# A change to a kernel

A Trainium2 kernel in raw Bass. Each change is traced through the code before it is run; then its result is given, and at the end why.

## The inputs

The reference program's inputs, by name, type and shape:

~~~text
L0_attn_x: float32 [2, 1024, 128]
L0_attn_w_down_q: float32 [64, 128]
L0_attn_w_down_kv: float32 [64, 128]
L0_attn_w_up_q: float32 [1024, 64]
L0_attn_w_up_k: float32 [1024, 64]
L0_attn_w_up_v: float32 [1024, 64]
L0_attn_w_out: float32 [128, 1024]
L0_attn_ln_scale: float32 [128]
L0_attn_ln_bias: float32 [128]
L0_ffn_gate_w: float32 [128, 8]
L0_ffn_gate_b: float32 [8]
L0_ffn_w1: float32 [8, 128, 512]
L0_ffn_b1: float32 [8, 512]
L0_ffn_w2: float32 [8, 512, 128]
L0_ffn_b2: float32 [8, 128]
L0_c: float32 [2, 128]
L0_wmod: float32 [128, 768]
~~~

## The kernel

This version passes the check below. Parts that the changes do not touch are left out, as marked.

~~~python
from contextlib import ExitStack
import numpy as np
import concourse.bass as bass
from concourse import mybir
ALU = mybir.AluOpType
ACT = mybir.ActivationFunctionType
AX = mybir.AxisListType
F32 = mybir.dt.float32
F32R = mybir.dt.float32r
I32 = mybir.dt.int32
P = 128
B, S, D = 2, 1024, 128
H, DH, LAT = 16, 64, 64
NT = B * S // P
TB = S // P
HP = H // 2
NPAIR = B * HP
HALF = 512
QUART = 256
NSTEP = 2 * TB
NGRP = NSTEP // 2
NMAX = 2 * TB
# ... lines 23 to 34 stand in the diff
WIDE_UNITS = [(1, 0), (0, 0), (1, 1), (0, 1)]
def ge(eng, sem, value):
    if value > 0:
        eng.wait_ge(sem, value)
def build(nc, t, out):
    ctx = ExitStack()
    with ctx:
        def sb(name, shape, dt=F32):
            return ctx.enter_context(nc.sbuf_tensor(name, shape, dt))
        def pb(name, shape=(P, HALF), dt=F32):
# ... lines 45 to 53 stand in the diff
        ck = sb("ck", [P, B * S], F32R)
        c_all = sb("c_all", [P, NT, LAT])
        ident = sb("ident", [P, P])
        ones = sb("ones", [P, 64])
        wmod_sb = sb("wmod_sb", [P, 6 * D])
        wd_sb = sb("wd_sb", [P, 2, 2 * LAT])
        c_col = sb("c_col", [P, B])
        c_e = sb("c_e", [P, 3, B])
        c_rep = sb("c_rep", [P, B, P])
        mod = sb("mod", [P, B, 6, D])
        lns = sb("lns", [P, 2])
        bst = sb("bst", [P, NT, 6])
        mv = sb("mv", [P, NT, 2])
# ... lines 67 to 86 left out
        k_hi = sb("k_hi", [P, 3, S], F32R)
        k_lo = sb("k_lo", [P, 3, S], F32R)
        hi_of, lo_of = (q_hi, k_hi), (q_lo, k_lo)
        one_row = sb("one_row", [P, P], F32R)
        neg_row = sb("neg_row", [P, 2, S], F32R)
        probs = sb("probs", [P, 4, 2, HALF])
        mx = sb("mx", [P, 2, 2, TB])
        nm = sb("nm", [P, 2, 2, 4], F32R)
        den = sb("den", [P, HALF])
        denc = sb("denc", [P, 2, 2, 4])
        rc = sb("rc", [P, 2, 2, 4])
        rc_col = sb("rc_col", [P, 2, 8])
        head_row = sb("head_row", [P, 2])
# ... lines 100 to 106 stand in the diff
        xs_dram = [nc.dram_tensor(f"xs_dram{b}", [NSL * P, ROW], F32, kind="Internal").ap() for b in range(B)]
        flat = lambda a: a.rearrange("p a n -> p (a n)")
        p_flat = probs[:].rearrange("p s h n -> p (s h n)")
        wuv_sb = w_first[0:64, 0:H * LAT].rearrange("p (h l) -> p h l", h=H)
        wo_sb = p_flat[0:64, 0:H * D].rearrange("p (h d) -> p h d", h=H)
        g_tmp, g_abs = [probs[:, 2 + n, 0, :].rearrange("p (b m d) -> p b m d", b=B, m=2) for n in range(2)]
# ... lines 113 to 134 stand in the diff
        rev = sb("rev", [P, E])
        thr = sb("thr", [P, TB])
        tix = sb("tix", [P, NSL])
# ... lines 138 to 140 left out
        cmp3 = sb("cmp3", [P, E, NSL])
        tcount = sb("tcount", [P, NSL])
        slot = sb("slot", [P, NT], I32)
        token = sb("token", [P, B * NSL], I32)
        eid = sb("eid", [P, B * NSL], I32)
        ps_s = pb("ps_s", (P, 4, HALF))
        ps_m = pb("ps_m", (P, 2, HALF))
        ps_o = pb("ps_o")
        ps_x = pb("ps_x")
        signals = {
# ... lines 151 to 204 left out
            "out_product": "half a pair's share of the output (tensor)",
# ... lines 206 to 211 left out
            "norm2": "second block input: batch 0's (gpsimd), then batch 1's by halves (vector)",
            "norm2_T": "half of it transposed (tensor)",
            "norm2_features": "and in SBUF (scalar)",
            "logit_product": "a batch's logits (tensor)",
            "logits": "biased, less their maximum (vector)",
            "logit_exp": "their exponentials (scalar)",
            "counts": "running counts of the experts' tokens (vector)",
            "counts_before": "summed over partitions (tensor)",
            "weighted": "a batch's tokens times their score (vector)",
            "slots": "first a batch's slots, then its tiles' experts (vector)",
            "slots_T": "a tile of slots transposed (tensor)",
            "slots_in": "and in SBUF (scalar, then vector)",
            "hidden_product": "a tile's hidden layer (tensor)",
# ... lines 225 to 234 stand in the diff
            sem(n) for n in ("c_in", "wmod_in", "lns_in", "down_in", "rot_in", "vo_in", "gatew_in")]
        x_in = [sem(f"x_in{b}") for b in range(B)]
        up_in = sem("up_in")
# ... lines 238 to 248 stand in the diff
            return NSTEP * p + st + 1
        def n_add(p, st):
# ... lines 251 to 254 left out
        def n_part(p, half):
            return 2 * p + half + 1
# ... lines 257 to 272 left out
        def unit_columns(q, u):
            if q < 2:
                w, half = WIDE_UNITS[u]
                return w, slice(half * HALF, (half + 1) * HALF)
# ... lines 277 to 284 left out
            return n_unit(q, max(need))
        def max_tile(n):
# ... lines 287 to 293 stand in the diff
        V_BANK = [ps_m[:, 0, :], ps_m[:, 0, :]]
        U_BANKS = [(ps_s[:, 0, :], ps_s[:, 1, :]), (ps_s[:, 2, :], ps_s[:, 3, :]), (ps_m[:, 0, :], ps_m[:, 1, :]), (ps_o[:], ps_x[:])]
        def unit_banks(q, u):
            return U_BANKS[u] if q < 2 else (ps_x[:, 0:QUART], ps_x[:, QUART:HALF])
        last_banks = [(ps_m[:, 0, :], ps_x[:]), (ps_x[:], ps_m[:, 1, :])]
        logit_bank = [ps_x[:], ps_m[:, 0, :]]
        count_bank = [ps_x[:], ps_m[:, 1, :]]
        def max_banks(q, n):
            return ps_s[:, 2 * (n % 2):2 * (n % 2) + 2, :] if q == 0 else ps_m[:]
        @block.tensor
        def _(pe):
            pe.wait_ge(s["cond_wide"], 1)
            pe.wait_ge(wmod_in, 16)
            for b in range(B):
                for n in range(2):
                    nc.tensor.matmul(ps_s[:, 2 * b + n, 0:3 * D], c_rep[:, b, :], wmod_sb[:, n * 3 * D:(n + 1) * 3 * D],
                                     start=True, stop=True).then_inc(s["mod_product"], 1)
            def folded():
                pe.wait_ge(vo_in, 32)
                for n, bank in enumerate((ps_m[:, 1, :], ps_o[:])):
# ... lines 314 to 369 left out
            def score(p, st):
# ... lines 371 to 378 left out
                if 0 < p < LAST and st in (11, 15):
                    pe.wait_ge(s["out_added"], n_part(p - 1, st == 15))
                if p == LAST and st == 13:
                    pe.wait_ge(s["out_added"], n_part(p - 1, 0))
# ... lines 383 to 424 left out
            def last_outputs(half):
                pe.wait_ge(s["sums_copied"], n_part(LAST, half))
                if half == 0:
                    pe.wait_ge(s["inverses"], n_den(LAST, 0))
                pe.wait_ge(s["out_added"], n_part(LAST, half) - 1)
# ... lines 430 to 434 left out
                ins.then_inc(s["out_product"], 1)
            def outputs(p, half, bank):
                pe.wait_ge(s["divided"], n_part(p, half))
                if p % HP == 0 and half == 0:
                    pe.wait_ge(s["g_gated"], p // HP + 1)
# ... lines 440 to 442 left out
                ins.then_inc(s["out_product"], 1)
# ... lines 444 to 492 left out
            def counts_before(b):
# ... lines 494 to 496 left out
                nc.tensor.matmul(count_bank[b][:, E:2 * E], ones_sq[:], last_tile, start=True, stop=True).then_inc(s["counts_before"], 1)
            for p in range(NPAIR):
                for g in range(NGRP):
# ... lines 500 to 535 left out
                    elif p > 0:
                        if g in (0, 4, 6):
                            pe.wait_ge(s["probs"], n_step(p, 2 * g + 1))
                        if g == 0:
                            denominators(p - 1, ps_s[:, 2, :])
                        if g == 4:
                            outputs(p - 1, 0, ps_s[:, 3, :])
                        if g == 6:
                            outputs(p - 1, 1, ps_s[:, 3, :])
            pe.wait_ge(s["probs"], NSTEP * NPAIR)
            den_steps(NSTEP - 2)
            pv(LAST, NSTEP - 2)
# ... lines 548 to 558 stand in the diff
                    pe.wait_ge(s["slots"], 2 * (k // (NA * GS)) + 2)
                    pe.wait_ge(weights_in, 16 * E)
                expert[k] = pe.value_load(eid[0:1, k:k + 1], min_val=0, max_val=E - 1)
                pe.wait_ge(s["slots_in"], k + 1)
                pe.wait_ge(expert_in[i], 16 * (k // (2 * GS) + 1))
                ge(pe, s["hidden"], k - 1)
                for c in range(4):
                    ins = nc.tensor.matmul(ps_s[:, i % 2, c * P:(c + 1) * P], w1_sb[i][:, c * P:(c + 1) * P], xT[i % 2],
                                           start=True, stop=True)
# ... lines 568 to 579 stand in the diff
            for k in range(NG * GS):
                up_e(k % (2 * GS), k)
                if k == T_LOG:
                    logits(1)
                if k + 1 < NG * GS and k + 1 != NA * GS:
                    slots_T((k + 1) % (2 * GS), k + 1)
                if k and k != NA * GS:
                    down_e((k - 1) % (2 * GS), k - 1)
                if k == NA * GS - 1:
                    down_e(k % (2 * GS), k)
                    slots_T((k + 1) % (2 * GS), k + 1)
                if k in T_FEAT:
# ... lines 592 to 596 left out
        def _(act):
            act.wait_ge(c_in, 16)
            nc.scalar.activation(c_e[:, 0, :], c_col[:], ACT.Exp, scale=-1.0).then_inc(s["cond_exp"], 1)
# ... lines 600 to 604 left out
            for n in range(4):
                act.wait_ge(s["mod_product"], n + 1)
                dst = mod[:, n // 2, 3 * (n % 2):3 * (n % 2) + 3, :].rearrange("p a d -> p (a d)")
                nc.scalar.copy(dst, ps_s[:, n, 0:3 * D]).then_inc(s["mod_copied"], 1)
            def normalised(dst, src, n):
                act.wait_ge(s["inv_ready"], n + 1)
                for k in range(TB, NT):
                    ins = nc.scalar.activation(dst[:, k, :], src[:, k, :], ACT.Identity, bias=shift[:, k - TB:k - TB + 1],
                                               scale=sd[:, 0, k:k + 1])
# ... lines 614 to 617 left out
            def folded_out():
                for n, bank in enumerate((ps_m[:, 1, :], ps_o[:])):
                    act.wait_ge(s["g_product"], n + 1)
                    nc.scalar.copy(g_raw[:, n * HALF:(n + 1) * HALF], bank).then_inc(s["g_copied"], 1)
            def features(g):
# ... lines 623 to 625 left out
                nc.scalar.activation(hT[:, g * HALF:(g + 1) * HALF], T_BANK[g], ACT.Identity,
                                     bias=lns[:, 1:2], scale=lns[:, 0:1]).then_inc(s["features"], 1)
            def latent_upper(n):
# ... lines 629 to 631 left out
                nc.scalar.copy((cq, ck)[w][:, c:c + HALF], C_BANK[n]).then_inc(s["latent_hi"], 1)
                if n >= 4:
                    nc.scalar.copy(latent_raw[n - 4], C_BANK[n][64:128, :]).then_inc(s["latent_copied"], 1)
            def values_out(b):
                act.wait_ge(s["value_product"], b + 1)
                nc.scalar.copy(c_all[:, TB * b:TB * b + TB, :].rearrange("p a l -> p (a l)"), V_BANK[b]).then_inc(s["values"], 1)
            def upper(q, u):
# ... lines 639 to 642 left out
                nc.scalar.copy(hi_of[w][:, q % 3, c], unit_banks(q, u)[0]).then_inc(s["upper"], 1)
            def expo(p, st):
# ... lines 645 to 650 left out
                nc.scalar.activation(probs[:, st % 4, :, :], ps_s[:, 2 * (st % 2):2 * (st % 2) + 2, :], ACT.Exp,
                                     scale=SCALE).then_inc(s["probs"], 1)
            def o_out(p, half):
                act.wait_ge(s["sums"], NSTEP * p + TB * half + TB)
                ge(act, s["out_product"], n_part(p, half) - (2 if half else 4))
                nc.scalar.copy(ou[:, buf(p, half), :], ps_o[:]).then_inc(s["sums_copied"], 1)
            def den_out(p, bank, half=0):
# ... lines 658 to 660 left out
                nc.scalar.copy(den[:], bank).then_inc(s["den_read"], 1)
# ... lines 662 to 665 left out
            def up_copy(u):
# ... lines 667 to 669 left out
                nc.scalar.copy(turn_b[u], swapped).then_inc(s["up_copied"], 1)
            def upper_1(u):
                w, c = unit_columns(1, u)
                act.wait_ge(s["pool_rotated"], u + 1)
                nc.scalar.copy(hi_of[w][:, 1, c], turn_a[u]).then_inc(s["pool_upper"], 1)
            root(3)
            normalised(h0, x_sb, 0).then_inc(s["norm1"], 1)
# ... lines 677 to 697 left out
            def h2_rows(tiles):
                act.wait_ge(s["inv2_ready"], 1)
                for k in tiles:
                    ins = nc.scalar.activation(h2[:, k, :], x_sb[:, k, :], ACT.Identity, bias=shift[:, k:k + 1],
                                               scale=sd[:, 0, k:k + 1])
                ins.then_inc(s["norm2_rows"], 1)
            def h2T_out(b, g):
                act.wait_ge(s["norm2_T"], 2 * b + g + 1)
                nc.scalar.copy(h2T[:, g * HALF:(g + 1) * HALF], ps_m[:, g, :] if b else ps_x[:]).then_inc(s["norm2_features"], 1)
# ... lines 707 to 733 left out
            def hidden(i, k):
                act.wait_ge(s["hidden_product"], k + 1)
                ge(act, s["y_product"], k - 1)
                for c in range(4):
                    ins = nc.scalar.activation(hid[i % 2][:, c * P:(c + 1) * P], ps_s[:, i % 2, c * P:(c + 1) * P], ACT.Relu,
                                               bias=b1_sb[i][:, c:c + 1])
                ins.then_inc(s["hidden"], 1)
            def slots_out(i, k):
                act.wait_ge(s["slots_T"], k + 1)
                ge(act, s["hidden_product"], k - 1)
# ... lines 744 to 750 stand in the diff
                    slots_out((k + 1) % (2 * GS), k + 1)
                hidden(k % (2 * GS), k)
                if 0 < k <= T_DVE:
                    y_out((k - 1) % (2 * GS), k - 1)
                if k in T_FEAT:
                    h2T_out(1, T_FEAT.index(k))
                if k == T_LOG:
                    exp_logits(1)
            for k in range(NA * GS, NG * GS):
                hidden(k % (2 * GS), k)
        @block.gpsimd
        def _(pool):
            V = nc.gpsimd
            V.memset(ident[:], 0.0).then_inc(s["pool_step"], 1)
            pool.wait_ge(s["pool_step"], 1)
            V.affine_select(out=ident[:], in_=ident[:], compare_op=ALU.not_equal, fill=1.0, base=0,
                            pattern=[[-1, P]], channel_multiplier=1).then_inc(s["tables"], 1)
            V.memset(ones_sq[:], 1.0)
# ... lines 769 to 776 stand in the diff
                            pattern=[[1, P]], channel_multiplier=-1)
            V.iota(rev[:], [[-1, E]], base=E, channel_multiplier=0, allow_small_or_imprecise_dtypes=True)
            V.iota(thr[:], [[P, TB]], base=0, channel_multiplier=0, allow_small_or_imprecise_dtypes=True)
            V.iota(tix[:], [[1, NSL]], base=0, channel_multiplier=0,
                   allow_small_or_imprecise_dtypes=True).then_inc(s["tables"], 1)
            def split(q):
# ... lines 783 to 785 left out
                tiles = lambda a: a.rearrange("p w a c -> p (w a) c")
                hi, lo, whole = tiles(wh[:, q % 2, :, :, :]), tiles(wl[:, q % 2, :, :, :]), tiles(wu[:])
                one = ones_sq[:].unsqueeze(1).to_broadcast([P, 4, P])
                V.tensor_tensor(hi, whole, one, ALU.mult).then_inc(s["weights_split"], 1)
# ... lines 790 to 795 left out
            def gated(b):
                pool.wait_ge(s["g_copied"], 2)
                pool.wait_ge(s["value_product"], b + 1)
                V.tensor_tensor(g_all[:, b, :, :], g_raw.rearrange("p (j d) -> p j d", d=D),
                                mod[:, b, 2:3, :].to_broadcast([P, HP, D]), ALU.mult).then_inc(s["g_gated"], 1)
            def residual(b, step):
                tb = slice(b * TB, (b + 1) * TB)
                if step == 0:
                    pool.wait_ge(s["tile_norm_1" if b else "tile_norm"], TB)
                    V.tensor_tensor(h0[:, tb, :], h0[:, tb, :], wide(b, 2), ALU.mult).then_inc(s["residual"], 1)
                else:
                    pool.wait_ge(s["residual"], 2 * b + 1)
                    V.tensor_tensor(x_sb[:, tb, :], x_sb[:, tb, :], h0[:, tb, :], ALU.add).then_inc(s["residual"], 1)
            def modulate(step):
# ... lines 810 to 815 left out
                V.tensor_tensor(hb, hb, wide(1, 1 - step), (ALU.mult, ALU.add)[step]).then_inc(s["modulated"], 1)
# ... lines 817 to 820 left out
            def latent_lower(n):
# ... lines 822 to 825 left out
                V.tensor_tensor(dst, latent_raw[n - 4], dst.bitcast(F32), ALU.subtract).then_inc(s["latent_lo"], 1)
            def turn_1(u):
# ... lines 828 to 832 left out
                V.tensor_tensor(a, a, cos_sb[:, c], ALU.mult).then_inc(s["pool_turned"], 1)
                V.tensor_tensor(b, b, sin_sb[:, c], ALU.mult).then_inc(s["pool_turned"], 1)
                pool.wait_ge(s["pool_turned"], 2 * u + 2)
                V.tensor_tensor(a, a, b, ALU.add).then_inc(s["pool_rotated"], 1)
# ... lines 837 to 849 left out
            def add(p, st):
                half, kt = divmod(st, TB)
                pool.wait_ge(s["probs"], n_step(p, st))
                if kt == 1:
                    first = probs[:, (st - 1) % 4, :, :]
                    ge(pool, s["den_product"], n_den(p + half - 2))
                else:
                    first = acc[:, buf(p, half), :, :]
                    pool.wait_ge(s["added"], n_add(p, st) - 1)
                V.tensor_tensor(acc[:, buf(p, half), :, :], first, probs[:, st % 4, :, :], ALU.add).then_inc(s["added"], 1)
            def inverse_root_0():
# ... lines 861 to 867 left out
                V.tensor_tensor(shift[:], mv[:, 0:TB, 0], v, ALU.mult).then_inc(step, 1)
                pool.wait_ge(step, 3)
                V.tensor_tensor(shift[:], zero[:, 0:TB], shift[:], ALU.subtract).then_inc(s["inv2_ready"], 1)
            def modulate_2(step):
# ... lines 872 to 876 left out
                V.tensor_tensor(hb, hb, wide(0, 4 - step), (ALU.mult, ALU.add)[step]).then_inc(s[("norm2_scaled", "norm2")[step]], 1)
            def inverse_root(half):
                v = sd[:, 0, TB + 4 * half:TB + 4 * half + 4]
                pool.wait_ge(s["var2_ready"], half + 2)
                V.tensor_tensor(v, v, half_neg[:, 0:4], ALU.pow).then_inc(s["inv2_ready"], 1)
            def scatter(b):
                pool.wait_ge(zeros_out, 16 * B)
                pool.wait_ge(s["slots"], 2 * b + 1)
                pool.wait_ge(s["weighted"], b + 1)
                for k in range(b * TB, (b + 1) * TB):
                    nc.gpsimd.indirect_dma_start(out=xs_dram[b], out_offset=bass.IndirectOffsetOnAxis(ap=slot[:, k:k + 1], axis=0),
                                                 in_=h0_row[:, k, :], in_offset=None).then_inc(scattered, 16)
            for p in range(LAST):
                for st in range(NSTEP):
                    if st % TB:
                        add(p, st)
                    if st == 0 and p == HP + 2:
                        inverse_root_0()
                    if st == 0 and p in (HP + 3, HP + 4):
                        modulate_2(p - HP - 3)
# ... lines 897 to 901 left out
                        pool.wait_ge(s["latent_lo"], p + 4)
                    if st == 0 and p < 4:
# ... lines 904 to 945 stand in the diff
            V = nc.vector
            def then(ins):
                seq[0] += 1
                ins.then_inc(s["vector_step"], 1)
                dve.wait_ge(s["vector_step"], seq[0])
# ... lines 951 to 967 left out
            def inverse(tiles, n):
# ... lines 969 to 971 left out
                if n >= 3:
                    V.scalar_tensor_tensor(out=shift[:], in0=mv[:, ts, 0], scalar=-1.0, in1=sd[:, 0, ts],
                                           op0=ALU.mult, op1=ALU.mult).then_inc(s["inv_ready"], 1)
# ... lines 975 to 993 left out
            normalise(h0, x_sb, T0).then_inc(s["norm0"], 1)
# ... lines 995 to 1011 left out
            def turn(q, u):
# ... lines 1013 to 1016 left out
                V.tensor_tensor(straight, straight, cos_sb[:, c], ALU.mult).then_inc(s["turned"], 1)
                part = tmp[:, 0:c.stop - c.start]
                ge(dve, s["rotated"], n - 1)
                V.tensor_tensor(part, swapped, sin_sb[:, c], ALU.mult).then_inc(s["turned"], 1)
                dve.wait_ge(s["turned"], 2 * n)
                V.tensor_tensor(straight, straight, part, ALU.add).then_inc(s["rotated"], 1)
# ... lines 1023 to 1041 left out
            V.tensor_scalar_add(mod[:, :, 1:5:3, :], mod[:, :, 1:5:3, :], 1.0).then_inc(s["mod_scales"], 1)
# ... lines 1043 to 1046 left out
            V.scalar_tensor_tensor(out=gates, in0=g_tmp, scalar=-1.0, in1=gates,
                                   op0=ALU.add, op1=ALU.mult).then_inc(s["gates"], 1)
# ... lines 1049 to 1068 left out
            def divide(p, half):
# ... lines 1070 to 1072 left out
                V.tensor_tensor(o, o, rr[:, half, :], ALU.mult).then_inc(s["divided"], 1)
            def out_add(p, half, bank):
                dve.wait_ge(s["out_product"], n_part(p, half))
                if p % HP == 0 and half == 0:
                    dve.wait_ge(s["residual"], 2 * (p // HP) + 2)
                k = (p // HP) * TB + 4 * half
                xt = x_sb[:, k:k + 4, :]
                V.tensor_tensor(xt, xt, bank.rearrange("p (t d) -> p t d", d=D), ALU.add).then_inc(s["out_added"], 1)
# ... lines 1081 to 1083 left out
            def out_add_last(half):
                dve.wait_ge(s["out_product"], n_part(LAST, half))
# ... lines 1086 to 1094 left out
                ins.then_inc(s["out_added"], 1)
                dve.wait_ge(s["out_added"], n_part(LAST, half))
# ... lines 1097 to 1109 left out
            def block_out(half):
                tiles = T1[4 * half:4 * half + 4]
# ... lines 1112 to 1119 left out
                V.tensor_tensor(h2[:, ts, :], h2[:, ts, :], wide(3), ALU.add).then_inc(s["norm2"], 1)
# ... lines 1121 to 1125 left out
            def judge(b):
                r = [by_tok(rt[b][:, n, :]) for n in range(8)]
                dve.wait_ge(s["logit_product"], b + 1)
                if b == 0:
                    dve.wait_ge(gatew_in, 32)
                    dve.wait_ge(s["tables"], 2)
                then(V.tensor_tensor(r[2], by_tok(logit_bank[b][:, 0:TB * E]), row(gb_sb[:]), ALU.add))
                then(V.reduce_max(rs[:, 0, :], r[2], AX.X))
                V.tensor_tensor(r[0], r[2], tok(rs[:, 0, :]), ALU.subtract).then_inc(s["logits"], 1)
            def choose(b):
                r = [by_tok(rt[b][:, n, :]) for n in range(8)]
                dve.wait_ge(s["logit_exp"], b + 1)
                then(V.reduce_sum(rs[:, 1, :], r[1], AX.X))
                then(V.reciprocal(rs[:, 2, :], rs[:, 1, :]))
                then(V.tensor_tensor(r[3], r[1], tok(rs[:, 2, :]), ALU.mult))
                then(V.reduce_max(rs[:, 3, :], r[3], AX.X))
                then(V.tensor_tensor(r[4], r[3], tok(rs[:, 3, :]), ALU.is_equal))
                then(V.tensor_tensor(r[4], r[4], row(rev[:]), ALU.mult))
                then(V.reduce_max(rs[:, 4, :], r[4], AX.X))
                then(V.tensor_tensor(r[5], r[4], tok(rs[:, 4, :]), ALU.is_equal))
                then(V.scalar_tensor_tensor(out=r[6], in0=r[5], scalar=-2.0, in1=r[3], op0=ALU.mult, op1=ALU.add))
                then(V.reduce_max(rs[:, 5, :], r[6], AX.X))
                then(V.tensor_tensor(r[7], r[6], tok(rs[:, 5, :]), ALU.is_equal))
                then(V.tensor_tensor(r[7], r[7], row(rev[:]), ALU.mult))
                then(V.reduce_max(rs[:, 6, :], r[7], AX.X))
                then(V.tensor_tensor(rs[:, 7, :], rs[:, 6, :], rs[:, 4, :], ALU.is_lt))
                then(V.scalar_tensor_tensor(out=rs[:, 7, :], in0=rs[:, 5, :], scalar=0.0, in1=rs[:, 7, :],
                                            op0=ALU.is_gt, op1=ALU.mult))
                V.tensor_tensor(rs[:, 5, :], rs[:, 5, :], rs[:, 7, :], ALU.mult)
                V.tensor_tensor(rs[:, 6, :], rs[:, 6, :], rs[:, 7, :], ALU.mult)
                then(V.tensor_scalar(rs[:, 8, :], rs[:, 7, :], -1.0, 1.0, ALU.mult, ALU.add))
                V.tensor_tensor(rs[:, 9, :], rs[:, 3, :], rs[:, 8, :], ALU.mult)
                then(V.tensor_tensor(rs[:, 4, :], rs[:, 4, :], rs[:, 8, :], ALU.mult))
                V.tensor_tensor(rs[:, 10, :], rs[:, 9, :], rs[:, 5, :], ALU.add)
                then(V.tensor_tensor(rs[:, 11, :], rs[:, 4, :], rs[:, 6, :], ALU.add))
                one_hot, count = rt[b][:, 8, :], rt[b][:, 9, :]
                then(V.tensor_tensor(by_exp(one_hot), rev[:].unsqueeze(2).to_broadcast([P, E, TB]),
                                     rs[:, 11, :].unsqueeze(1).to_broadcast([P, E, TB]), ALU.is_equal))
                V.tensor_tensor_scan(count, again[:], one_hot, 0.0, ALU.mult, ALU.add).then_inc(s["counts"], 1)
                dve.wait_ge(s["counts"], b + 1)
            def scaled(b):
                for k in range(b * TB, (b + 1) * TB):
                    ins = V.tensor_scalar(xw[:, k, :], h2[:, k, :], rs[:, 10, k - b * TB:k - b * TB + 1], None, ALU.mult)
                ins.then_inc(s["weighted"], 1)
            def find_slots(b):
                one_hot, count, at = rt[b][:, 8, :], rt[b][:, 9, :], rt[b][:, 10, :]
                dve.wait_ge(s["counts_before"], b + 1)
                then(V.tensor_copy(cn[:, 0:2, :].rearrange("p a e -> p (a e)"), count_bank[b][:, 0:2 * E]))
                then(V.tensor_tensor(cmp3[:, :, 0:TB], cn[:, 1, :].unsqueeze(2).to_broadcast([P, E, TB]),
                                     thr[:].unsqueeze(1).to_broadcast([P, E, TB]), ALU.is_gt))
                then(V.reduce_sum(cn[:, 2, :], cmp3[:, :, 0:TB], AX.X))
                then(V.tensor_tensor_scan(cn[:, 3, :], ones_sq[:, 0:E], cn[:, 2, :], 0.0, ALU.mult, ALU.add))
                then(V.tensor_tensor(cn[:, 4, :], cn[:, 3, :], cn[:, 2, :], ALU.subtract))
                then(V.scalar_tensor_tensor(out=cn[:, 5, :], in0=cn[:, 4, :], scalar=float(P), in1=cn[:, 0, :],
                                            op0=ALU.mult, op1=ALU.add))
                then(V.tensor_tensor(by_exp(at), by_exp(count), cn[:, 5, :].unsqueeze(2).to_broadcast([P, E, TB]), ALU.add))
                then(V.tensor_tensor(at, at, one_hot, ALU.mult))
                then(V.reduce_sum(rs[:, 0, :], at.rearrange("p (e t) -> p t e", e=E), AX.X))
                V.tensor_scalar_add(slot[:, b * TB:(b + 1) * TB], rs[:, 0, :], -1.0).then_inc(s["slots"], 1)
                then(V.tensor_tensor(cmp3[:], cn[:, 3, :].unsqueeze(2).to_broadcast([P, E, NSL]),
                                     tix[:].unsqueeze(1).to_broadcast([P, E, NSL]), ALU.is_le))
                then(V.reduce_sum(tcount[:], cmp3[:].rearrange("p e t -> p t e"), AX.X))
                V.tensor_scalar(eid[:, b * NSL:(b + 1) * NSL], tcount[:], float(E - 1), None, ALU.min).then_inc(s["slots"], 1)
                dve.wait_ge(s["slots"], 2 * b + 2)
# ... lines 1190 to 1222 left out
            scaled(0)
            find_slots(0)
            divide(p - 1, 0)
            divide(p - 1, 1)
            out_add(p - 1, 0, ps_s[:, 3, :])
            out_add(p - 1, 1, ps_x[:])
            recip_last(0)
            for half in range(2):
                out_add_last(half)
                block_stats(T1[4 * half:4 * half + 4])
                block_norm(T1[4 * half:4 * half + 4])
# ... lines 1234 to 1243 stand in the diff
                V.tensor_copy(xT[i % 2], ps_s[:, 2, 0:P]).then_inc(s["slots_in"], 1)
            def y_out(i, k):
# ... lines 1246 to 1259 stand in the diff
                if k < NG * GS - 1:
                    slots_out((k + 1) % (2 * GS), k + 1)
                if k % GS == 0:
                    token_ids(k // GS)
                if k > NA * GS:
# ... lines 1265 to 1267 left out
        def _(sp):
            def weights(q):
                ge(sp, s["weights_split"], 2 * q)
                sp.dma_start(wu[:], t["wqk"][q % HP]).then_inc(up_in, 16)
# ... lines 1272 to 1291 left out
            def inv_spread(p, halves):
                sp.wait_ge(inv_out, 16 * (p + 1))
                for half in halves:
# ... lines 1295 to 1304 stand in the diff
            def tokens(g):
                sp.dma_start(x_sb[:, 4 * g:4 * g + 4, :],
                             t["x"][4 * g * P:4 * (g + 1) * P, :].rearrange("(t p) d -> p t d", p=P)).then_inc(x_in[g // 2], 16)
            sp.dma_start(c_col[:], t["c_t"]).then_inc(c_in, 16)
            tokens(0)
            tokens(1)
# ... lines 1311 to 1314 left out
            tokens(2)
            tokens(3)
# ... lines 1317 to 1320 left out
            weights(1)
            sp.dma_start(gw_sb[:], t["gate_w"]).then_inc(gatew_in, 16)
# ... lines 1323 to 1330 stand in the diff
            max_rows(0, 1)
            weights(3)
            for p in range(NPAIR):
                if p > 0:
                    max_rows(p, 1)
                    if p == LAST:
                        sp.wait_ge(s["rotated"], all_units(LAST))
                        sp.wait_ge(s["weights_split"], 2 * NPAIR)
                        sp.wait_ge(s["g_gated"], B)
# ... lines 1340 to 1342 left out
                    inv_spread(p - 1, (0, 1))
                if p < LAST:
# ... lines 1345 to 1352 stand in the diff
                e = sp.value_load(eid[0:1, k:k + 1], min_val=0, max_val=E - 1)
# ... lines 1354 to 1374 stand in the diff
                if g == NA:
                    sp.wait_ge(s["slots"], 4)
# ... lines 1377 to 1384 stand in the diff
    cos = np.concatenate([np.cos(freqs), np.cos(freqs)], -1)[:, ::2].T
    sin = np.concatenate([np.sin(freqs), np.sin(freqs)], -1)[:, ::2].T
    return (np.ascontiguousarray(np.concatenate([cos] * 4), dtype=np.float32),
            np.ascontiguousarray(np.concatenate([-sin, sin] * 2), dtype=np.float32))
def layout(i):
    def up(w):
        w = np.asarray(w).reshape(HP, 2, DH // 2, 2, LAT).transpose(0, 4, 1, 3, 2)
        w = np.stack([w, w[:, :, :, ::-1]], 2).reshape(HP, LAT, 2, P)
# ... lines 1393 to 1423 left out
~~~

## The check

Each version is built for the chip and then run in the instruction-level simulator with its race detector on. The run must end, and the outputs must be finite and agree with the reference within bounds. A version can fail by a data race, a semaphore race, a deadlock, NaN or inf, wrong values, a read of memory that it has not written, or a refusal by the build. The simulator fills memory that was never written with NaN and refuses most reads of bytes that still belong to an earlier tile.

## Change 1, to the kernel above

~~~diff
--- before.py
+++ after.py
@@ -23,12 +23,14 @@
 E, F = 8, 512
 NSL = TB + E - 1
 GS = 3
-NY = 14
+NY = 8
+NR = 4
 NG = B * NSL // GS
 NA = NG // B
 FOLD = H // 2 * D + F // P + D
 WROW = F + F // P + D
-ROW = D + 4
+PAD = 4
+ROW = D + PAD + D
 EPS = 1e-5
 SCALE = 0.125
 UNITS = [(1, 0), (1, 1), (0, 0), (1, 2), (1, 3), (0, 1), (0, 2), (0, 3)]
@@ -45,9 +47,9 @@
             return ctx.enter_context(nc.psum_tensor(name, list(shape), dt))
         def sem(name):
             return ctx.enter_context(nc.semaphore(name))
-        x_sb = sb("x_sb", [P, NT, D])
         h0_row = sb("h0", [P, NT, ROW])
         h0 = h0_row[:, :, 0:D]
+        x_sb = h0_row[:, :, D + PAD:ROW]
         hn = sb("hn", [P, NT, D])
         hT = sb("hT", [P, B * S])
         cq = sb("cq", [P, B * S], F32R)
@@ -100,7 +102,7 @@
         ou = sb("ou", [P, 3, HALF])
         h2T = sb("h2T", [P, S])
         xs_row = sb("xs_row", [P, 2, GS, ROW])
-        moe = sb("moe", [P, 2 * GS + 2, D])
+        moe = sb("moe", [P, 2, D])
         hid_sb = sb("hid_sb", [P, 2, HALF])
         rt_sb = sb("rt_sb", [P, 12, TB * E])
         rd_dram = nc.dram_tensor("rd_dram", [2, 2, HALF], F32, kind="Internal").ap()
@@ -113,22 +115,22 @@
         g_raw = w_first[:, 0:HP * D]
         turn_a = [hid_sb[:, n, :] for n in range(2)] + [rr[:, 0, :], acc[:, 2, 0, :]]
         turn_b = [h2T[:, n * HALF:(n + 1) * HALF] for n in range(2)] + [rr[:, 1, :], acc[:, 2, 1, :]]
-        latent_raw = [moe[:].rearrange("p a d -> p (a d)")[64:128, n * HALF:(n + 1) * HALF] for n in range(2)]
-        latent_raw.append(xs_row[:].rearrange("p g t d -> p (g t d)")[64:128, 0:HALF])
+        latent_raw = [xs_row[:].rearrange("p g t d -> p (g t d)")[64:128, n * HALF:(n + 1) * HALF] for n in range(3)]
         latent_raw.append(rt_sb[:].rearrange("p a d -> p (a d)")[64:128, 0:HALF])
         g_all = hT[:].rearrange("p (b j d) -> p b j d", b=B, d=D)
         h2, xw = hn, h0
         w1_sb = [ring[:, i, 0:F] for i in range(2 * GS)]
         b1_sb = [ring[:, i, F:F + F // P] for i in range(2 * GS)]
         b2_sb = [ring[:, i, F + F // P:WROW] for i in range(2 * GS)]
-        ys = [moe[:, n, :] for n in range(2 * GS)]
-        ys += [c_all[:].rearrange("p t d -> p (t d)")[:, n * D:(n + 1) * D] for n in range(NY - 2 * GS)]
-        xT = [moe[:, 2 * GS + n, :] for n in range(2)]
+        ys = [c_all[:].rearrange("p t d -> p (t d)")[:, n * D:(n + 1) * D] for n in range(NY)]
+        xT = [moe[:, n, :] for n in range(2)]
+        xs = [xs_row[:, n, :, :] for n in range(2)]
+        xs += [hT[:, n * GS * ROW:(n + 1) * GS * ROW].rearrange("p (t d) -> p t d", d=ROW) for n in range(2)]
         hid = [hid_sb[:, n, :] for n in range(2)]
         rt = [rt_sb[:], wmod_sb[:].rearrange("p (a n) -> p a n", a=12)]
         gw_sb = sb("gw_sb", [P, E])
         gb_sb = sb("gb_sb", [P, E])
-        zero = sb("zero", [P, ROW])
+        zero = sb("zero", [P, D + PAD])
         tri = sb("tri", [P, P])
         ones_sq = sb("ones_sq", [P, P])
         half_neg = sb("half_neg", [P, TB])
@@ -225,10 +227,8 @@
             "hidden": "with bias and relu (scalar)",
             "y_product": "a tile's outputs (tensor)",
             "y_copied": "and in SBUF (scalar, from tile T_DVE on vector with b2)",
-            "y_scaled": "times the gate, the first tiles (gpsimd)",
-            "y_scaled_1": "from tile T_DVE on (vector)",
-            "token_ids": "the tokens of a group's slots, batch 0 (gpsimd)",
-            "token_ids_1": "batch 1 (vector)",
+            "finished": "times the gate, plus the tokens' x (vector)",
+            "token_ids": "the tokens of a group's slots (vector)",
         }
         s = {n: sem("s_" + n) for n in signals}
         c_in, wmod_in, lns_in, down_in, rot_in, vo_in, gatew_in = [
@@ -238,11 +238,10 @@
         row_placed = [sem(f"row_placed{n}") for n in range(2)]
         den_cols_in, inv_out, inv_in = sem("den_cols_in"), sem("inv_out"), sem("inv_in")
         zeros_out, scattered = sem("zeros_out"), sem("scattered")
-        group_in = [sem(f"group_in{n}") for n in range(2)]
+        group_in = [sem(f"group_in{n}") for n in range(NR)]
         weights_in = sem("weights_in")
         expert_in = [sem(f"expert_in{n}") for n in range(2 * GS)]
         placed = [sem(f"placed{n}") for n in range(NY)]
-        base_out = [sem(f"base_out{b}") for b in range(B)]
         block = ctx.enter_context(nc.Block())
         LAST = NPAIR - 1
         def n_step(p, st):
@@ -287,7 +286,7 @@
             return 4 * (n // TB) + n % TB // 2, n % 2
         def rows(h):
             return slice(64 * h, 64 * h + 64)
-        T_FEAT, T_LOG, T_CN, T_SCAT, T_DVE = (0, 2), 3, 6, 6, 7
+        T_FEAT, T_LOG, T_CN, T_SCAT, T_DVE = (0, 2), 3, 6, 4, 6
         T_BANK = [ps_s[:, 0, :], ps_s[:, 1, :], ps_m[:, 0, :], ps_m[:, 1, :]]
         C_BANK = [ps_s[:, 2, :], ps_s[:, 3, :], ps_s[:, 0, :], ps_s[:, 1, :],
                   ps_m[:, 0, :], ps_m[:, 1, :], ps_o[:], ps_x[:]]
@@ -548,11 +547,11 @@
             pv(LAST, NSTEP - 1)
             den_columns(1)
             def slots_T(i, k):
-                g = i // GS
-                if i % GS == 0:
-                    pe.wait_ge(group_in[g % 2], 16 * (k // (2 * GS) + 1))
+                g = k // GS
+                if k % GS == 0:
+                    pe.wait_ge(group_in[g % NR], 16 * (g // NR + 1))
                 ge(pe, s["slots_in"], k)
-                nc.tensor.transpose(ps_s[:, 2, 0:P], xs_row[:, g % 2, i % GS, 0:D], ident[:]).then_inc(s["slots_T"], 1)
+                nc.tensor.transpose(ps_s[:, 2, 0:P], xs[g % NR][:, k % GS, 0:D], ident[:]).then_inc(s["slots_T"], 1)
             expert = {}
             def up_e(i, k):
                 if k % (NA * GS) == 0:
@@ -568,12 +567,13 @@
                 ins.then_inc(s["hidden_product"], 1)
             def down_e(i, k):
                 pe.wait_ge(s["hidden"], k + 1)
-                ge(pe, s["y_copied"], k)
+                ge(pe, s["y_copied"], k - 3)
+                y = ps_s[:, 3, k % 4 * D:(k % 4 + 1) * D]
                 for c in range(4):
-                    ins = nc.tensor.matmul(ps_s[:, 3, 0:D], hid[i % 2][:, c * P:(c + 1) * P],
+                    ins = nc.tensor.matmul(y, hid[i % 2][:, c * P:(c + 1) * P],
                                            w2_all[:, expert[k], c * P:(c + 1) * P], start=(c == 0), stop=(c == 3 and k >= T_DVE))
                 if k < T_DVE:
-                    ins = nc.tensor.matmul(ps_s[:, 3, 0:D], ones_sq[0:1, :], b2_sb[i][0:1, :], start=False, stop=True)
+                    ins = nc.tensor.matmul(y, ones_sq[0:1, :], b2_sb[i][0:1, :], start=False, stop=True)
                 ins.then_inc(s["y_product"], 1)
             slots_T(0, 0)
             last_outputs(1)
@@ -744,7 +744,7 @@
                 nc.scalar.copy(xT[i % 2], ps_s[:, 2, 0:P]).then_inc(s["slots_in"], 1)
             def y_out(i, k):
                 act.wait_ge(s["y_product"], k + 1)
-                nc.scalar.copy(ys[k % NY], ps_s[:, 3, 0:D]).then_inc(s["y_copied"], 1)
+                nc.scalar.copy(ys[k % NY], ps_s[:, 3, k % 4 * D:(k % 4 + 1) * D]).then_inc(s["y_copied"], 1)
             slots_out(0, 0)
             for k in range(NA * GS):
                 if k + 1 < NA * GS:
@@ -769,8 +769,8 @@
             V.memset(half_neg[:], -0.5)
             V.memset(again[:], 1.0).then_inc(s["pool_step"], 1)
             V.memset(zero[:, 0:D], 0.0)
-            V.memset(zero[:, D:ROW].bitcast(I32), 1 << 20).then_inc(s["pool_step"], 1)
-            V.iota(h0_row[:, :, D:ROW].bitcast(I32), [[P, NT], [0, ROW - D]], base=0, channel_multiplier=1)
+            V.memset(zero[:, D:D + PAD].bitcast(I32), 1 << 20).then_inc(s["pool_step"], 1)
+            V.iota(h0_row[:, :, D:D + PAD].bitcast(I32), [[P, NT], [0, PAD]], base=0, channel_multiplier=1)
             pool.wait_ge(s["pool_step"], 3)
             V.memset(again[:].rearrange("p (e t) -> p e t", e=E)[:, :, 0:1], 0.0)
             V.affine_select(out=tri[:], in_=ones_sq[:], compare_op=ALU.is_gt, fill=0.0, base=0,
@@ -904,42 +904,19 @@
                         residual(p // 2, p % 2)
                     if st == 0 and p == 4:
                         gated(1)
-            def token_ids(g):
-                pool.wait_ge(group_in[g % 2], 16 * (g // 2 + 1))
-                V.tensor_copy(token[:, GS * g:GS * g + GS],
-                              xs_row[:, g % 2, :, D].bitcast(I32)).then_inc(s["token_ids"], 1)
             def place(k):
-                if k < NA * GS:
-                    pool.wait_ge(s["token_ids"], k // GS + 1)
-                else:
-                    pool.wait_ge(s["token_ids_1"], k // GS - NA + 1)
-                if k < T_DVE:
-                    pool.wait_ge(s["y_scaled"], k + 1)
-                else:
-                    pool.wait_ge(s["y_scaled_1"], k - T_DVE + 1)
+                pool.wait_ge(s["token_ids"], k // GS + 1)
+                pool.wait_ge(s["finished"], k + 1)
                 nc.gpsimd.indirect_dma_start(out=out, out_offset=bass.IndirectOffsetOnAxis(ap=token[:, k:k + 1], axis=0),
-                                             in_=ys[k % NY], in_offset=None, bounds_check=NT * P - 1, oob_is_err=False,
-                                             compute_op=ALU.add).then_inc(placed[k % NY], 16)
-            def scale(k):
-                pool.wait_ge(s["y_copied"], k + 1)
-                V.tensor_tensor(ys[k], ys[k], mod[:, 0, 5, :], ALU.mult).then_inc(s["y_scaled"], 1)
+                                             in_=ys[k % NY], in_offset=None, bounds_check=NT * P - 1,
+                                             oob_is_err=False).then_inc(placed[k % NY], 16)
             scatter(0)
             inverse_root(0)
-            token_ids(0)
-            token_ids(1)
             inverse_root(1)
-            pool.wait_ge(base_out[0], 16)
             for k in range(NG * GS):
                 if k == T_SCAT:
                     scatter(1)
-                    token_ids(4)
-                if k == NA * GS:
-                    pool.wait_ge(base_out[1], 16)
-                if k < T_DVE:
-                    scale(k)
                 place(k)
-                if k in (1, 4):
-                    token_ids(k // GS + 2)
         @block.vector
         def _(dve):
             seq = [0]
@@ -1234,10 +1211,6 @@
                 block_out(half)
                 if half == 0:
                     recip_last(1)
-            judge(1)
-            choose(1)
-            scaled(1)
-            find_slots(1)
             def slots_out(i, k):
                 dve.wait_ge(s["slots_T"], k + 1)
                 dve.wait_ge(s["hidden_product"], k - 1)
@@ -1246,14 +1219,31 @@
                 dve.wait_ge(s["y_product"], k + 1)
                 ge(dve, placed[k % NY], 16 * (k // NY))
                 y = ys[k % NY]
-                V.tensor_tensor(y, ps_s[:, 3, 0:D], b2_sb[i], ALU.add).then_inc(s["y_copied"], 1)
+                V.tensor_tensor(y, ps_s[:, 3, k % 4 * D:(k % 4 + 1) * D], b2_sb[i], ALU.add).then_inc(s["y_copied"], 1)
+                finish(k)
+            def finish(k):
                 dve.wait_ge(s["y_copied"], k + 1)
-                V.tensor_tensor(y, y, mod[:, k // (NA * GS), 5, :], ALU.mult).then_inc(s["y_scaled_1"], 1)
+                y = ys[k % NY]
+                then(V.tensor_tensor(y, y, mod[:, k // (NA * GS), 5, :], ALU.mult))
+                V.tensor_tensor(y, y, xs[k // GS % NR][:, k % GS, D + PAD:ROW], ALU.add).then_inc(s["finished"], 1)
             def token_ids(g):
-                dve.wait_ge(group_in[g % 2], 16 * (g // 2 + 1))
-                V.tensor_copy(token[:, GS * g:GS * g + GS],
-                              xs_row[:, g % 2, :, D].bitcast(I32)).then_inc(s["token_ids_1"], 1)
+                dve.wait_ge(group_in[g % NR], 16 * (g // NR + 1))
+                V.tensor_copy(token[:, GS * g:GS * g + GS], xs[g % NR][:, :, D].bitcast(I32)).then_inc(s["token_ids"], 1)
+            token_ids(0)
+            token_ids(1)
+            finish(0)
+            finish(1)
+            judge(1)
+            choose(1)
+            finish(2)
+            finish(3)
+            scaled(1)
+            find_slots(1)
+            finish(4)
+            finish(5)
             for k in range(T_DVE, NA * GS):
+                if k % GS == 0:
+                    token_ids(k // GS)
                 y_out(k % (2 * GS), k)
             slots_out(GS, NA * GS)
             for k in range(NA * GS, NG * GS):
@@ -1295,10 +1285,6 @@
                     for h in range(2):
                         sp.dma_start(rr[64 * h:64 * h + 64, half, :],
                                      rd_dram[half, h:h + 1, :].to_broadcast([64, HALF])).then_inc(inv_in, 16)
-            def base(b):
-                sp.wait_ge(s["out_added"], n_part(HP * (b + 1) - 1, 1))
-                sp.dma_start(out[b * S:(b + 1) * S, :].rearrange("(t p) d -> p t d", p=P),
-                             x_sb[:, b * TB:(b + 1) * TB, :]).then_inc(base_out[b], 16)
             def expert_weights(e0, e1):
                 for e in range(e0, e1):
                     sp.dma_start(w2_all[:, e, :], t["expert_w2"][e]).then_inc(weights_in, 16)
@@ -1323,8 +1309,8 @@
             sp.dma_start(gb_sb[:], t["gate_b"].to_broadcast([P, E])).then_inc(gatew_in, 16)
             sp.wait_ge(s["tables"], 2)
             for b in range(B):
-                sp.dma_start(xs_dram[b].rearrange("(t p) d -> p t d", p=P),
-                             zero[:].unsqueeze(1).to_broadcast([P, NSL, ROW])).then_inc(zeros_out, 16)
+                sp.dma_start(xs_dram[b][:, 0:D + PAD].rearrange("(t p) d -> p t d", p=P),
+                             zero[:].unsqueeze(1).to_broadcast([P, NSL, D + PAD])).then_inc(zeros_out, 16)
             weights(2)
             sp.wait_ge(s["constants"], 1)
             max_rows(0, 0)
@@ -1345,8 +1331,6 @@
                     max_rows(p + 1, 0)
                 if p + 4 <= LAST:
                     weights(p + 4)
-                if p == HP + 1:
-                    base(0)
             def expert_data(g, par, i):
                 k = g * GS + i
                 ge(sp, s["y_copied"], k - 2 * GS + 1)
@@ -1354,21 +1338,17 @@
                 sp.dma_start(ring[:, par * GS + i, :], t["experts"][e]).then_inc(expert_in[par * GS + i], 16)
             def slots_in(g, par):
                 b, n = divmod(g, NA)
-                ge(sp, s["slots_T"], GS * (g - 1))
-                if g < NA + 2:
-                    ge(sp, s["token_ids"], g - 1)
-                else:
-                    sp.wait_ge(s["token_ids_1"], g - 1 - NA)
+                if g in (2, 3):
+                    sp.wait_ge(s["out_product"], n_part(LAST, 1))
+                ge(sp, s["finished"], GS * (g - 3))
                 sp.wait_ge(scattered, 16 * TB * (b + 1))
                 rows = xs_dram[b][n * (GS * P):(n + 1) * (GS * P), :].rearrange("(t p) d -> p t d", p=P)
-                sp.dma_start(xs_row[:, par, :, :], rows).then_inc(group_in[par], 16)
+                sp.dma_start(xs[g % NR], rows).then_inc(group_in[g % NR], 16)
             def group(g, par):
                 expert_data(g, par, 0)
                 slots_in(g, par)
                 expert_data(g, par, 1)
                 expert_data(g, par, 2)
-                if g == 1:
-                    base(1)
             sp.wait_ge(s["divided"], n_part(LAST - 1, 1))
             sp.wait_ge(s["slots"], 2)
             for g in range(NG):
@@ -1377,8 +1357,6 @@
                 group(g, g % 2)
             for n in range(NY):
                 sp.wait_ge(placed[n], 16 * ((NG * GS - 1 - n) // NY + 1))
-            for b in range(B):
-                sp.wait_ge(base_out[b], 16)
 def tables():
     inv_freq = 1.0 / 10000.0 ** (np.arange(0, DH, 2, dtype=np.float32) / DH)
     freqs = np.outer(np.arange(S, dtype=np.float32), inv_freq)
~~~

### Trace

**Step 1. The hunks, in order.**
- Constants: `NY` 14→8, `NR = 4`, and `ROW` 132→260 (h 0:128, pad 128:132, x 132:260).
- `x_sb` becomes a strided view of `h0_row`.
- `moe` shrinks from 8 to 2 rows, and `xs_row` grows with `ROW`.
- `latent_raw[0..2]` moves to `xs_row`. `ys` is now 8 slices of `c_all`. `xs[2..3]` lie in `hT`. `zero` is 132 wide.
- Signals: `finished` and one `token_ids` replace the scaled pair and the token pair. `group_in` has four semaphores and `base_out` goes.
- `T_SCAT` 6→4, `T_DVE` 7→6.
- Tensor: `slots_T` reads `xs[g % NR]`. `down_e` writes quarter `k % 4` of `ps_s[:, 3]` and waits for `y_copied` k-3.
- Scalar: `y_out` reads that quarter.
- Gpsimd: `iota` and `memset` touch the pad only. `place` becomes a plain scatter, and `token_ids` and `scale` go.
- Vector: `finish` and calls of `token_ids` for batch 0 are added, and `judge(1)` to `find_slots(1)` move.
- Sync: the zero DMA covers columns 0:132 only, `base` goes, and `slots_in` has new waits.

**Step 2. Space and aliases.** `x_sb` frees 16·128·4 = 8192 bytes per partition and `h0` takes the same. `xs_row` grows by 6·128·4 = 3072 and `moe` shrinks by 3072. The net is nil.
- `latent_raw[2]` ends at 1536, and `xs_row` holds 2·3·260 = 1560.
- `xs[3]` ends at 1560 of `hT`'s 2048.
- `c_all` holds 16·64 = 1024 = 8·128, enough for `ys`.

All of these fit.

**Step 3. Reuse of `hT`.** `g_all` fills `hT` and tensor reads it up to the last output product. Groups 2 and 3 have `sp.wait_ge(s["out_product"], n_part(LAST, 1))`, a value of 32, the last part. `last_outputs(1)` stands before the expert loop and after `slots_T(0, 0)`, which needs only group 0, so the wait is met. It closes for both order and progress.

**Step 4. Reuse of the four `xs` slots.** Group 4 refills slot 0 after `finished` ≥ 3, group 5 after 6, group 9 after 18. `finish(k)` is the last reader of tile k. It follows `y_copied`, hence tensor's transpose, and follows `token_ids` on the vector queue. `group_in[1]` for group 5 is awaited at 16·2 = 32, matching groups 1 and 5. This ring is sound.

**Step 5. Can the waits form a cycle?**
- Vector runs `token_ids(0)`, `token_ids(1)`, `finish(0)`, `finish(1)`, `judge(1)`. The last needs `logits(1)`, issued by tensor in trip 3, whose earlier needs are scalar's and sync's, or vector's signals given before `token_ids(0)`.
- `finish(3)` needs `down_e(3)` in trip 4, and scalar copies it without vector's help.
- `find_slots(1)` needs the second `counts_before`. The call is not printed, and `T_CN` is 6. Trip 6 needs group 2, whose data need `y_copied` 1 to 3.
- Gpsimd places tiles 0 to 3, then runs `scatter(1)`. That needs `finished` 4, which vector gives before `scaled(1)`.
- In batch 1, group 7's first weights need `y_copied` ≥ 21-6+1 = 16, that is tile 15, while tensor asks for tile 21 only in trip 20.
- Tile 8 reuses `ys[0]` after `placed[0]` ≥ 16; tile 29 waits on `placed[5]` ≥ 48.

No cycle appears.

**Step 6. Removed waits and the output.** `base` and its `base_out` waits leave together. Each token has a one-hot expert and hence one slot, so the plain scatter can cover every output row. `place` waits for `token_ids` k//3+1; vector issues groups 0 and 1 early, groups 2 to 4 at k = 6, 9, 12, and the rest in the last loop. The counts agree.

**Step 7. Are two engines in PSUM bank 3 at once?** Formerly `down_e(k)` waited for `y_copied` k, so the copy of tile k-1 was over. Now `down_e(1)` has `ge(pe, s["y_copied"], -2)`, which is no wait. Scalar's order in trip 1 is `slots_out(2)`, `hidden(1)`, `y_out(0)`. Tensor's `down_e(1)` waits for `hidden` ≥ 2, set before `y_out(0)`. Its preceding `up_e(2)` and `slots_T(3)` wait for `slots_in` 3, set earlier still. Nothing orders `down_e(1)`, writing columns 128:256, after `y_out(0)`, reading 0:128.

The Trainium skill's PSUM page says that a TensorE write and a ScalarE read in one bank and quadrant collide even at disjoint columns. The bytes are disjoint, but the bank rule is broken on possible schedules. From tile 6 on the same holds for vector. The first matmul's flag clears only written-bits of finished groups, so values are not hurt that way.

**Step 8. Who writes the x columns of `xs_dram`?** Two writers are printed. The zero DMA now targets `xs_dram[b][:, 0:D + PAD]`, columns 0:132. `scatter(b)` writes whole 260-wide rows from `h0_row[:, k, :]`, but only at occupied slots. A batch has 1024 tokens and NSL·P = 15·128 = 1920 slots, so 896 rows never receive columns 132:260, whatever the routing. The tensor is `kind="Internal"`, so no input fills it.

`slots_in` then reads `xs_dram[b][n * (GS * P):(n + 1) * (GS * P), :]`, full rows, five groups covering all 1920. So 896 rows bring 128 never-written values each into `xs`, which are NaN by the simulator's rule. `finish` adds `xs[k // GS % NR][:, k % GS, D + PAD:ROW]` to `y` and makes NaN in `ys`.

The pad id `1 << 20` exceeds `bounds_check=NT * P - 1`, so `place` drops those rows and the output itself stays clean. The read of unwritten DRAM still happens, on every schedule. The old zero DMA covered all 132 columns of the old row, so no such read existed.

**Step 9. x in the scattered rows.** `scatter` waits for `weighted`, which vector sets after its own `out_add` on that batch's `x_sb`, so occupied rows carry final x. The pad written by `iota` is disjoint from x and h. This holds.

**Step 10. Weighing.** Two faults stand. The unwritten columns read by `slots_in` are certain, and they are met with the first groups holding empty slots. The shared bank 3 comes no earlier than `down_e(1)`. The forecast is a read of never-written memory. NaN on the way is the same fault seen one step later at `finish`, and the bank conflict is next. If such reads go unnoticed because the rows are dropped, only the bank question stands before a pass.

Verdict before the run: it reads memory that it has not written, or goes out of bounds (chance of passing: 17 in 100).

### Result

The version produced NaN or inf.

~~~text
NonfiniteError: xs_dram0 has 26496 nan elements, 26.53846153846154%
~~~

## Trying a fix

Step 8 found it. In `xs_dram0`, 26496 NaNs are 207 empty rows times 128 x columns; 26.53846153846154% makes the read 99840 elements, one group's 384·260. A second zero DMA must fill those columns, and `scatter` must await all `2 * B` DMAs.

~~~diff
--- before.py
+++ after.py
@@ -881,5 +881,5 @@
                 V.tensor_tensor(v, v, half_neg[:, 0:4], ALU.pow).then_inc(s["inv2_ready"], 1)
             def scatter(b):
-                pool.wait_ge(zeros_out, 16 * B)
+                pool.wait_ge(zeros_out, 32 * B)
                 pool.wait_ge(s["slots"], 2 * b + 1)
                 pool.wait_ge(s["weighted"], b + 1)
@@ -1312,4 +1312,6 @@
                 sp.dma_start(xs_dram[b][:, 0:D + PAD].rearrange("(t p) d -> p t d", p=P),
                              zero[:].unsqueeze(1).to_broadcast([P, NSL, D + PAD])).then_inc(zeros_out, 16)
+                sp.dma_start(xs_dram[b][:, D + PAD:ROW].rearrange("(t p) d -> p t d", p=P),
+                             zero[:, 0:D].unsqueeze(1).to_broadcast([P, NSL, D])).then_inc(zeros_out, 16)
             weights(2)
             sp.wait_ge(s["constants"], 1)
~~~

The two DMAs per batch cover columns 0:132 and 132:260, so every row that `slots_in` reads is written. `scatter` waits for 64, all four DMAs, so no zero can overwrite a scattered row. No SBUF is added. The main risk is what the NaN hid: the shared bank `ps_s[:, 3]` of step 7, or a left-out line that also uses `zeros_out`. A pass is the likelier end. Chance of passing: 77 in 100.

The patched version failed with a data race.

~~~text
PsumBankConflict: PSUM bank conflict (core 0): PE WRITE(ps_s) and the earlier Activation READ(ps_s) both use PSUM bank 3, partitions 0-31, and nothing orders them: the earlier instruction is Activation instruction #502 and engine PE is only synchronized with Activation instructions through #501. Two engines may not access one 2048-byte PSUM bank within the same 32-partition quadrant at the same time, reads included and whether or not their bytes overlap (here partitions 0-127 on Activation and 0-127 on PE): the bank is one single-ported RAM per partition and the hardware does not arbitrate. On trn2 the NEFF runs to completion and NRT reports TRAINIUM_NC_ERROR_TYPE_PSUM_COLLISION (NRT_EXEC_COMPLETED_WITH_ERR, code 1004), a colliding read can return corrupted data and a colliding Activation or DVE write is mostly dropped; measured for every pairing of a PE write, an Activation read or write and a DVE read or write in one block, clean across quadrants and across banks. Order the two with a semaphore wait, or put them on different banks. (neuron-cc's scheduler fences such pairs, in a pas
~~~

### A second try, on top of the first

The NaN is gone, and a second fault that it hid now shows. The message, cut at "in a pas", names a PE write and an earlier Activation read of `ps_s` in bank 3, with PE ordered only behind #501, not #502. Likely pair, as step 7 traced: `down_e` writing one quarter of `ps_s[:, 3]` while `y_out` still reads another. The change set it off with `ge(pe, s["y_copied"], k - 3)`: `down_e(k)` then knows only tile k-4's copy done, which protects the bytes of quarter `k % 4` but not the bank. With the quarters in one bank, a repair must order every earlier read before the write. Waiting for `y_copied` k does so for scalar and, from tile 6, for vector. Moving quarters to `ps_o` or `ps_x` would need orders against their other users.

~~~diff
--- before.py
+++ after.py
@@ -568,5 +568,5 @@
             def down_e(i, k):
                 pe.wait_ge(s["hidden"], k + 1)
-                ge(pe, s["y_copied"], k - 3)
+                ge(pe, s["y_copied"], k)
                 y = ps_s[:, 3, k % 4 * D:(k % 4 + 1) * D]
                 for c in range(4):
~~~

Tile k's read waits for `y_product` k+1, and the next write now waits for that read, so bank 3 alternates. A cycle is the new risk: scalar's `y_out(k - 1)` follows only `slots_out(k + 1)` and `hidden(k)`, both fed before `down_e(k)`; vector reaches `y_out(6)` after `find_slots(1)`, likely fed in trip 6, before `down_e(7)`. No buffer moves. Another hidden fault, such as an unordered reuse of `c_all` by `ys`, remains possible. Chance of passing: 77 in 100.

The patched version passed the check.

The run confirms both repairs in the simulator; the patched version was not run on a chip. The patch cures both faults, giving up the overlap of `down_e(k)` with tile k-1's copy. The quarters stay, but no longer allow it. In the second forecast "follows only" is false: on scalar's queue `exp_logits(1)` also precedes `y_out(3)`. The message names neither function: the pair in bank 3 was read from the printed `down_e` and `y_out`, and the pass bears it out, since the last patch changes only that wait. Trip 6 was a guess at a left-out line.

## Why change 1 failed

Two rules decide the case. By the check's text a read must find written memory; the old zero DMA covered the whole 132-column row. By the Trainium skill's PSUM page two engines must not use one bank and quadrant at once; the old wait for `y_copied` k kept them apart.

By the code the unwritten columns would not harm a chip's output, since `bounds_check` drops the empty rows; the bank conflict could.

The trace in hindsight. The forecast named the right fault but another of the check's kinds: it said a read of unwritten memory, and the result is NaN or inf. Step 8 decided it. Step 1 is false in a detail that decides nothing: `latent_raw[2]` lay in `xs_row` before the change, and only its columns there move.

Step 10 is false in placing NaN "one step later at `finish`": the message names `xs_dram0` itself, the source of the group's read. Its ranking of the bank conflict as next was right: with the columns zeroed, the run reported the conflict of step 7, and the patched version had to order it.

Step 5 says of tile 3 that scalar copies it "without vector's help". In trip 3 scalar runs `exp_logits(1)` before that copy, and its body is left out; it likely waits for vector's `logits`. Vector runs `judge(1)` before `finish(3)`, so this closes no cycle. The patched version's pass agrees with the finding of no cycle, with one wait tighter than step 5 traced. Steps 3 and 5 rested partly on left-out lines: the uses of `g_all` and the calls of `counts_before`.

To carry over. When a scratch row is widened and a scatter fills only some rows, check that the clearing DMA covers every column that the full-row read takes, and that the scatter's wait counts every clearing DMA. When a wait is loosened because a PSUM bank is cut into parts, check the order of two engines' accesses by bank and quadrant, not by bytes.
